# A change to a kernel

A Trainium2 kernel in raw Bass. Each change is traced through the code before it is run; then its result is given, and at the end why.

## The inputs

From the reference program:

~~~python
kernel_name = 'mk_conv_seq_d4_conv_nchw256_r2_3ae6a3'
~~~

The reference program's inputs, by name, type and shape:

~~~text
x: float32 [4, 128, 96, 96]
L0_conv_mag_w: float32 [128, 128]
L0_conv_mag_b: float32 [128]
L0_conv_phase_w: float32 [256, 256]
L0_conv_phase_b: float32 [256]
L0_conv_mag_gamma: float32 [128]
L0_conv_mag_beta: float32 [128]
L0_conv_mag_mean: float32 [128]
L0_conv_mag_var: float32 [128]
L0_conv_phase_gamma: float32 [256]
L0_conv_phase_beta: float32 [256]
L0_conv_phase_mean: float32 [256]
L0_conv_phase_var: float32 [256]
L0_conv_alpha: float32 [1]
L1_conv_cv1_w: float32 [64, 128]
L1_conv_cv1_b: float32 [64]
L1_conv_scale_w: float32 [1, 64, 1, 1]
L1_conv_in_proj_w: float32 [128, 64]
L1_conv_conv_w: float32 [64, 1, 3, 3]
L1_conv_conv_b: float32 [64]
L1_conv_x_proj_w: float32 [4, 10, 64]
L1_conv_dt_w: float32 [4, 64, 8]
L1_conv_dt_b: float32 [4, 64]
L1_conv_A_logs: float32 [256, 1]
L1_conv_Ds: float32 [256]
L1_conv_ln_g: float32 [64]
L1_conv_ln_b: float32 [64]
L1_conv_out_proj_w: float32 [64, 64]
L1_conv_cv2_w: float32 [128, 64]
L1_conv_cv2_b: float32 [128]
L2_conv_cpe1_w: float32 [128, 1, 3, 3]
L2_conv_cpe1_b: float32 [128]
L2_conv_n1_g: float32 [128]
L2_conv_n1_b: float32 [128]
L2_conv_inproj_w: float32 [128, 128]
L2_conv_inproj_b: float32 [128]
L2_conv_actproj_w: float32 [128, 128]
L2_conv_actproj_b: float32 [128]
L2_conv_dwc_w: float32 [128, 1, 3, 3]
L2_conv_dwc_b: float32 [128]
L2_conv_qk_w: float32 [128, 256]
L2_conv_qk_b: float32 [256]
L2_conv_lepe_w: float32 [128, 1, 3, 3]
L2_conv_lepe_b: float32 [128]
L2_conv_outproj_w: float32 [128, 128]
L2_conv_outproj_b: float32 [128]
L2_conv_cpe2_w: float32 [128, 1, 3, 3]
L2_conv_cpe2_b: float32 [128]
L2_conv_n2_g: float32 [128]
L2_conv_n2_b: float32 [128]
L2_conv_fc1_w: float32 [128, 512]
L2_conv_fc1_b: float32 [512]
L2_conv_fc2_w: float32 [512, 128]
L2_conv_fc2_b: float32 [128]
L3_conv_weight: float32 [128, 128, 3, 3]
~~~

## The kernel

This version passes the check below. Parts that the changes do not touch are left out, as marked.

~~~python
from contextlib import ExitStack
import numpy as np
import concourse.bass as bass
from concourse import mybir
F32 = mybir.dt.float32
BF16 = mybir.dt.bfloat16
ACT = mybir.ActivationFunctionType
ALU = mybir.AluOpType
ds = bass.ds
P = 128
CM = 64
ROWS = 8
# ... lines 13 to 18 stand in the diff
EPS = 1e-5
TAPS = [(0, 0), (0, -1), (0, 1), (-1, 0), (1, 0), (-1, -1), (-1, 1), (1, -1), (1, 1)]
VECTOR_TAPS = (1, 2, 3, 4, 5, 6)
CHAIN = 1 + len(VECTOR_TAPS)
HOST_COLS = ["mag_b", "mag_gamma", "mag_beta", "mag_mean", "mag_var", "ph_b", "ph_gamma", "ph_beta", "ph_mean", "ph_var",
             "alpha", "l1_dtb0", "l1_dtb1", "l1_A0", "l1_A1", "l1_gb", "l1_scale", "l1_cb", "l1_cv1b", "cv2_b",
             "cpe1_b", "n1_g", "n1_b", "in_b", "act_b", "dwc_b", "q_b", "lepe_b", "out_b", "cpe2_b", "n2_g", "n2_b",
             "fc2_b", "fc1_b", "taps", "l1taps", "l1_D"]
CHIP_COLS = ["fc1_o", "mag_s", "mag_o", "mag_ns", "mag_no", "ph_s", "ph_o", "ph_ns", "ph_no", "nalpha", "xz_b",
             "in_o", "act_o", "q_bs", "q_b1", "q_nb", "w3_s", "spare", "zero", "one", "part", "eps", "tiny", "Dsum", "root", "root2"]
def tap_column(tap):
    return 3 * (tap[0] + 1) + tap[1] + 1
def pipelined(eng, count, stages, unrolled=False):
    deepest = max(lag for lag, _ in stages)
    def step(t, parity, whole):
        for lag, stage in stages:
            if whole or 0 <= t - lag < count:
                stage(t - lag, (parity - lag) % 2)
    start = min(deepest + 1, count)
    pairs = 0 if unrolled else (count - 1 - start) // 2
    for t in range(start):
        step(t, t % 2, False)
    if pairs >= 2:
        with eng.Fori(0, pairs, 1) as k:
            for u in range(2):
                step(2 * k + (start + u), (start + u) % 2, True)
        start += 2 * pairs
    for t in range(start, count + deepest):
        step(t, t % 2, False)
# ... lines 48 to 65 left out
def overlapped(eng, count, runs, static=()):
    def blocks(t):
        return [[t - start - lag for lag, _ in stages] for start, stages in runs]
    def active(t):
        found = []
        for n, bs in enumerate(blocks(t)):
            if any(0 <= b < count for b in bs):
                if n in static or not all(1 <= b <= count - 2 for b in bs):
# ... lines 74 to 96 left out
def build(nc, t, out):
    B, _, S, _ = t["x"].shape
    NB = S // ROWS
    N = S * S
    BLK = ROWS * S
    HC = HALF * S
    SP = S + 2
# ... lines 104 to 109 left out
    def done(i, b):
        return i * NB + (b + (1 + CREDIT))
# ... lines 112 to 116 left out
    with ctx:
# ... lines 118 to 121 left out
        psum = ctx.enter_context(nc.psum_tensor("psum", [P, 8, BANK], F32))
        def pair(bank):
            return psum[:, bank:bank + 2, 0:HC]
        bu_flat = psum[:, 4:6, :].rearrange("p a c -> p (a c)")[:, 0:BLK]
        def rows_of(ap):
            return ap.rearrange("p a (r w) -> p a r w", w=S)
        R = [sb(f"region{k}", [P, REGION]) for k in range(4)]
# ... lines 129 to 132 left out
        def prow(k, b, dh=0, dw=0, rows=ROWS, skip=0):
            return padded(k)[:, ds(ROWS * b + (1 + dh + skip), rows), 1 + dw:1 + dw + S]
        work = sb("work", [P, 6 * BLK + 2 * REP])
        def tile(n):
            return work[:, n * BLK:(n + 1) * BLK]
        def region_tile(k, n):
            return R[k][:, n * BLK:(n + 1) * BLK]
        def halves(ap):
            return ap.rearrange("p (a c) -> p a c", a=2)
        def by_rows(ap):
            return ap.rearrange("p (a r w) -> p a r w", a=2, w=S)
# ... lines 144 to 147 left out
        ident = mat("ident")
        cen128 = mat("cen128")
        avg128 = mat("avg128")
        headmask = mat("headmask")
# ... lines 152 to 164 left out
        w_in, w_act, w_q, w_out = mat("w_in"), mat("w_act"), mat("w_q"), mat("w_out")
# ... lines 166 to 168 left out
        kmean = [mat(f"kmean{j}") for j in range(2)]
# ... lines 170 to 177 left out
        groups = {"fc1_b": 4, "taps": 36, "l1taps": 6, "l1_D": 4, "fc1_o": 4, "q_bs": 4, "q_b1": 2, "q_nb": 2}
# ... lines 179 to 184 left out
        def col(name, n=0, rows=slice(0, P)):
            return cols[rows, at[name] + n:at[name] + n + 1]
        def tap_weight(conv, tap):
            return col("taps", 9 * convs.index(conv) + tap_column(tap))
        def chain_tap(eng, i, conv, n, k, tile_of):
            def stage(b, p):
                tgt = by_row(tile_of(p))
                eng.wait_ge(tap_done[n - 1], tapped(i, b))
                eng.scalar_tensor_tensor(out=tgt, in0=prow(k, b, *TAPS[n]), scalar=tap_weight(conv, TAPS[n]), in1=tgt,
                                         op0=ALU.mult, op1=ALU.add).then_inc(tap_done[n], 1)
            return stage
        def chain_tile(p):
            return region_tile(0, p)
# ... lines 198 to 247 left out
        f1_bias = signal("f1_bias", "v")
        f1_min = signal("f1_min", "a")
        f1_exp = signal("f1_exp", "a")
        f1_vT = signal("f1_vT", "a")
# ... lines 252 to 259 left out
        kv_vec = sem("kv_vec")
        f2_q = signal("f2_q", "p")
        f2_min = signal("f2_min", "a")
        f2_exp = signal("f2_exp", "a")
        f2_phi = signal("f2_phi", "v")
        f2_qc = signal("f2_qc", "g")
        f2_qs = signal("f2_qs", "g")
# ... lines 267 to 275 left out
        f2_out = signal("f2_out", "p")
        f2_t2 = signal("f2_t2", "v")
# ... lines 278 to 376 left out
        def is_first(b):
            return isinstance(b, int) and b == 0
# ... lines 379 to 420 left out
        def _(sp):
# ... lines 422 to 446 left out
            def middle(i):
# ... lines 448 to 504 left out
                def load_ch_table(b, p):
                    sp.wait_ge(f2_qc, done(i, b - 2))
                    sp.wait_ge(f2_qs, done(i, b - 2))
# ... lines 508 to 523 left out
                pipelined(sp, NB - 2, [(0, lambda b, p: load_ch_table(b + 2, p)), (0, lambda b, p: load_shifted(b + 2, p))])
            pipelined(sp, NB, [(0, load_x(0))])
            with sp.Fori(0, B - 1, 1) as i:
                middle(i)
                pipelined(sp, NB, [(0, load_x(i + 1)), (1, store(i))])
            middle(B - 1)
            pipelined(sp, NB, [(0, store(B - 1))])
# ... lines 531 to 533 left out
        def _(g):
            credit(g, "g")
            g.wait_ge(ready, 1)
            def middle(i):
                def clear_frame(image, last=1):
                    g.memset(image[:, 0:1, :], 0.0)
                    g.memset(image[:, SP - last:SP, :], 0.0)
                    g.memset(image[:, 1:SP - last, 0:1], 0.0)
                    g.memset(image[:, 1:SP - last, SP - 1:SP], 0.0).then_inc(borders, 1)
                all_done(g, i - 1, *G_ALL)
                g.sem_inc(image_begun, 1)
                clear_frame(padded(3), last=2)
# ... lines 546 to 553 left out
                def add_y(sweep, b, p):
# ... lines 555 to 559 left out
                    g.tensor_tensor(y, y, tile(4 + p), ALU.add).then_inc(c["y"], 1)
# ... lines 561 to 564 left out
                pipelined(g, NB, [(0, gate)])
# ... lines 566 to 568 left out
                def turned(b, p):
# ... lines 570 to 572 left out
                    g.tensor_tensor(region_tile(3, 4 + p), tile(p), region_tile(3, 2 * p), ALU.mult).then_inc(f2_qc, 1)
                    g.tensor_tensor(region_tile(3, 6 + p), tile(p), region_tile(3, 2 * p + 1), ALU.mult).then_inc(f2_qs, 1)
# ... lines 575 to 577 left out
                pipelined(g, NB, [(2, turned), (3, ta)])
# ... lines 579 to 583 left out
        def _(a):
# ... lines 585 to 594 left out
            def relus(i):
                def stage(b, p):
# ... lines 597 to 599 left out
                    a.activation(low_pos[p], low, ACT.Relu, bias=col("mag_o"), scale=col("mag_s"))
                    a.activation(low_neg[p], low, ACT.Relu, bias=col("mag_no"), scale=col("mag_ns"))
                    a.activation(halves(hs_pos[p]), pair(0), ACT.Relu, bias=col("ph_o"), scale=col("ph_s"))
                    a.activation(halves(hs_neg[p]), pair(0), ACT.Relu, bias=col("ph_no"), scale=col("ph_ns"))\
                        .then_inc(l0_relu, 1)
                return stage
            def silu_z(i):
                def stage(b, p):
                    if is_first(b):
                        a.wait_ge(borders, i * 5 + 1)
                    a.wait_ge(a_mm, done(i, b))
                    for half, up in ((slice(0, CM), 0), (slice(CM, P), 1)):
                        a.activation(pad_rows(3, b, half, up=up), rows_of(pair(3))[0:CM], ACT.Identity,
                                     bias=col("xz_b", rows=slice(0, CM)))
                    a.activation(halves(flat(1, b)[CM:P]), pair(3)[CM:P], ACT.Silu, bias=col("xz_b", rows=slice(CM, P)))\
                        .then_inc(a_act, 1)
                return stage
            def scale_out(i, bank):
                def stage(b, p):
                    a.wait_ge(h_mm, done(i, b))
                    a.wait_ge(h_store[p], landed(i, b, p))
                    a.activation(halves(tile(p)), pair(bank(p)), ACT.Copy, scale=col("w3_s")).then_inc(h_scale, 1)
                return stage
            def conv_run(i):
                def silu_u(b, p):
                    a.wait_ge(b_mm, done(i, b))
                    a.activation(halves(flat(2, b)[0:CM]), pair(2 * p)[0:CM], ACT.Silu, bias=col("l1_cb", rows=slice(0, CM)))
                    turned = R[2][CM:P, 0:N].rearrange("p (w h) -> p h w", h=S)[:, ds(ROWS * b, ROWS), :]
                    a.activation(turned.rearrange("p (a r) w -> p a r w", a=2), rows_of(pair(2 * p))[CM:P], ACT.Silu,
                                 bias=col("l1_cb", rows=slice(CM, P))).then_inc(b_act, 1)
                return [(3, silu_u)]
            def middle(i, following_runs):
                def soft(sweep, b, p):
# ... lines 633 to 636 left out
                    a.activation(halves(tile(p)), pair(2 * p), ACT.Abs, bias=col(f"l1_dtb{sweep}")).then_inc(c["abs"], 1)
                    a.wait_ge(c["abs"], done(i, b))
                    a.activation(tile(p), tile(p), ACT.Exp, scale=-1.0).then_inc(c["exp"], 1)
                    a.activation(pair(2 * p), pair(2 * p), ACT.Relu, bias=col(f"l1_dtb{sweep}")).then_inc(c["relu"], 1)
                    a.wait_ge(c["exp"], done(i, b))
                    a.activation(tile(p), tile(p), ACT.Ln, bias=col("one")).then_inc(c["log"], 1)
                def decay(sweep, b, p):
                    c = c_sets[sweep]
                    a.wait_ge(c["step"], done(i, b))
                    if sweep == 0 or is_first(b) or (isinstance(b, int) and b == 1):
# ... lines 647 to 652 left out
                def turned(b, p):
                    a.wait_ge(d_yc, done(i, b - 2))
                    y = R[3][CM:P, 0:N].rearrange("p (w h) -> p h w", h=S)[:, ds(ROWS * b, ROWS), :]
                    a.activation(by_row(tile(4 + p))[CM:P], y, ACT.Copy).then_inc(d_turned, 1)
                def squares(b, p):
                    a.wait_ge(d_yc, done(i, b))
                    a.wait_ge(d_norm, done(i, b - 2))
                    a.activation(halves(tile(p)), pair(2 * p), ACT.Square).then_inc(d_sq, 1)
                def root(b, p):
                    a.wait_ge(d_var, done(i, b))
                    a.activation(halves(tile(p)), pair(4), ACT.Ln, bias=col("eps")).then_inc(d_log, 1)
# ... lines 664 to 667 left out
                norm_run = [(0, turned), (2, root), (1, squares)]
                def first_tap(b, p):
                    a.wait_ge(g_t, done(i, b - 2))
                    a.wait_ge(f2_t2, done(i, following(b)))
                    a.activation(by_row(chain_tile(p)), prow(1, b), ACT.Identity, scale=tap_weight("cpe2", TAPS[0]),
                                 bias=col("cpe2_b")).then_inc(tap_done[0], 1)
                def squares(b, p):
                    if is_first(b):
# ... lines 676 to 678 left out
                    a.activation(halves(tile(2 + p)), pair(2 + 2 * p), ACT.Square).then_inc(e1["sq"], 1)
                def root(b, p):
                    a.wait_ge(e1["var"], done(i, b))
                    a.activation(halves(tile(2 + p)), pair(6), ACT.Ln, bias=col("eps")).then_inc(e1["log"], 1)
                    a.wait_ge(e1["log"], done(i, b))
                    a.activation(tile(2 + p), tile(2 + p), ACT.Exp, scale=-0.5).then_inc(e1["rstd"], 1)
                def cpe1_centre(b, p):
                    if isinstance(b, int) and b < 2:
# ... lines 687 to 692 left out
                def silu_act(b, p):
                    a.wait_ge(e2_mm, done(i, b))
                    a.activation(halves(flat(2, b)), pair(0), ACT.Silu, bias=col("act_o")).then_inc(e2_act, 1)
# ... lines 696 to 698 left out
                def dwc_centre(b, p):
                    if is_first(b):
# ... lines 701 to 706 left out
                def stage(b, p):
                    a.wait_ge(e2_v, done(i, b))
                    a.wait_ge(f1_mm, done(i, b - 2))
                    a.activation(by_row(region_tile(3, p)), prow(0, b), ACT.Copy).then_inc(f1_stage, 1)
                def key_exp(b, p):
                    kin = token_psum(p)
                    if isinstance(b, int) and b < 2:
                        a.wait_ge(e2_v, done(i, NB - 2 + b))
                    a.wait_ge(f1_bias, done(i, b))
                    a.wait_ge(f1_kv, done(i, b - 2))
                    a.activation(tile(2 + p), tile(p), ACT.Relu, scale=-1.0).then_inc(f1_min, 1)
                    a.wait_ge(f1_min, done(i, b))
                    a.activation(tile(2 + p), tile(2 + p), ACT.Exp, scale=-1.0).then_inc(f1_exp, 1)
                    a.activation(by_tile(tile(4 + p)), kin[:, :, P:2 * P], ACT.Copy).then_inc(f1_vT, 1)
                overlapped(a, NB, [(0, norm_run), (NB + 1, cpe1_run), (2 * NB - 2, dwc_run),
                                   (3 * NB + 2, [(0, stage), (2, key_exp)])])
                def query_exp(b, p):
# ... lines 724 to 746 stand in the diff
                    a.activation(halves(tile(2 + p)), pair(2), ACT.Square).then_inc(g_sq, 1)
                def g_root(b, p):
                    a.preload_act_table_set("natural_log_exp_and_others")
                    a.wait_ge(g_var, done(i, b))
                    a.activation(halves(tile(2 + p)), pair(6), ACT.Ln, bias=col("eps")).then_inc(g_log, 1)
                    a.wait_ge(g_log, done(i, b))
                    a.activation(tile(2 + p), tile(2 + p), ACT.Exp, scale=-0.5).then_inc(g_rstd, 1)
                def gelu(j):
                    def stage(b, p):
                        a.wait_ge(g_fc1, steps(i, b, 4, 4 * CREDIT + j + 1))
                        a.activation(halves(tile(4 + j)), pair(0), ACT.Gelu, bias=col("fc1_o", j)).then_inc(g_gelu, 1)
                    return stage
                def sign(b, p):
                    a.wait_ge(g_x3, done(i, b))
                    a.activation(signs()[:, ds(ROWS * b + 1, ROWS), 1:1 + S],
                                 flat(3, b).rearrange("p (r w) -> p r w", w=S), ACT.Sign).then_inc(g_sign, 1)
# ... lines 763 to 771 left out
            pipelined(a, NB, [(0, scale_out(B - 1, lambda p: 5 * p))])
        @block.tensor
        def _(pe):
# ... lines 775 to 786 left out
            pe.matmul(psum[:, 3, 0:1], rhs_l1, col("l1_cv1b", rows=slice(0, CM)), start=True, stop=True)
            pe.matmul(psum[:, 3, 2:3], raw_in, col("n1_b"), start=True, stop=True)
            pe.matmul(psum[:, 3, 3:4], raw_act, col("n1_b"), start=True, stop=True)
            for j in range(4):
                last = pe.matmul(psum[:, 3, 4 + j:5 + j], raw_fc1[:, P * j:P * (j + 1)], col("n2_b"), start=True, stop=True)
            last.then_inc(setup_pe, 1)
            pe.wait_ge(ready, 1)
            def product(bank, terms):
                for s in range(2):
                    for n, (weights, moving) in enumerate(terms):
                        last = pe.matmul(psum[:, bank + s, 0:HC], weights[:, :], moving(s),
                                         start=(n == 0), stop=(n == len(terms) - 1))
                return last
            def flat_rows(k, b):
                return lambda s: R[k][:, ds(BLK * b + HC * s, HC)]
            def image_rows(k, b, dh=0, dw=0):
                return lambda s: prow(k, b, dh, dw, rows=HALF, skip=HALF * s)
            def static(ap):
                return lambda s: ap[:, HC * s:HC * (s + 1)]
            def shifted_taps(conv, bank, p, fresh):
                rows = shifted_rows(p).rearrange("p (j r w) -> p j r w", j=4, w=SP)
                for dw in range(3):
                    for j in range(4):
                        for s in range(2):
                            c0, half = P * dw + 32 * j, slice(CM * s, CM * s + CM)
                            last = pe.matmul(psum[32 * j:32 * j + 32, bank + s, 0:HC], shifted[conv][half, c0:c0 + 32],
                                             rows[half, j, :, dw:dw + S], start=(fresh and dw == 0), stop=(dw == 2))
                return last
            def l0(i):
                def stage(b, p):
                    pe.wait_ge(l0_high, done(i, b))
                    pe.wait_ge(l0_relu, done(i, b - 1))
                    product(0, [(ph_a, lambda s: high[p][:, 1 + HALF * s:1 + HALF * (s + 1), :]),
# ... lines 820 to 823 left out
            def xz(i):
                def stage(b, p):
                    pe.wait_ge(l0_out, done(i, b))
                    pe.wait_ge(a_act, done(i, b - 1))
                    product(3, [(w_xz, image_rows(0, b))]).then_inc(a_mm, 1)
                return stage
            def l3(i, bank, lag):
                def stage(b, p):
                    if is_first(b):
# ... lines 833 to 836 left out
                    for s in range(2):
                        for n, (dh, dw) in enumerate(TAPS):
                            k = tap_column((dh, dw))
                            last = pe.matmul(psum[:, bank(p) + s, 0:HC], w3[:, P * k:P * (k + 1)],
                                             signs()[:, ds(ROWS * b + (1 + dh + HALF * s), HALF), 1 + dw:1 + dw + S],
                                             start=(n == 0), stop=(n == 8))
                    last.then_inc(h_mm, 1)
                return stage
            def conv_run(i):
                def l1_conv(b, p):
                    if isinstance(b, int) and b < 2:
# ... lines 848 to 850 left out
                    for n in range(3):
                        for s in range(2):
                            half = slice(CM * s, CM * s + CM)
                            rows = padded(3)[half, ds(ROWS * b + (2 + (HALF - 1) * s), HALF), n:n + S]
                            pe.matmul(psum[:, 2 * p + s, 0:HC], lower[n][half, :], rows, start=(n == 0), stop=False)
                    pe.wait_ge(b_taps[2], done(i, b))
                    for s in range(2):
                        last = pe.matmul(psum[:, 2 * p + s, 0:HC], same_half[:, :], static(tile(6 + p))(s), start=False,
                                         stop=True)
                    last.then_inc(b_mm, 1)
                return [(3, l1_conv)]
            def middle(i, following_runs):
                def dt(sweep, b, p):
                    scanned(pe, i, sweep, "step", b, 2)
                    product(2 * p, [(w_dt[sweep], flat_rows(2, sweep_block(sweep, b)))]).then_inc(c_sets[sweep]["dt"], 1)
                def bc(sweep, b, p):
# ... lines 867 to 873 left out
                    product(6, [(w_C[sweep], flat_rows(2, sweep_block(sweep, b)))]).then_inc(c["C"], 1)
                all_done(pe, i, b_act)
                chained(pe, NB, [(3, bc), (0, dt)])
                def yc(b, p):
# ... lines 878 to 880 left out
                    product(2 * p, [(cen64, static(tile(4 + p)))]).then_inc(d_yc, 1)
                def var(b, p):
                    pe.wait_ge(d_sq, done(i, b))
                    pe.wait_ge(d_log, done(i, b - 1))
                    product(4, [(avg128, static(tile(p)))]).then_inc(d_var, 1)
                def l1_out(b, p):
                    pe.wait_ge(d_gate, done(i, b))
                    pe.wait_ge(d_out, done(i, b - 1))
                    product(6, [(w_l1out, flat_rows(1, b))]).then_inc(d_mm, 1)
                norm_run = [(4, l1_out), (2, var), (1, yc)]
                def convolve(b, p):
                    if is_first(b):
# ... lines 893 to 897 left out
                def centre(b, p):
                    pe.wait_ge(e1["t"], done(i, b))
                    pe.wait_ge(e1["tn"], done(i, b - 2))
                    product(2 + 2 * p, [(cen128, image_rows(1, b))]).then_inc(e1["yc"], 1)
                def var(b, p):
                    if is_first(b):
# ... lines 904 to 908 left out
                    product(6, [(avg128, static(tile(2 + p)))]).then_inc(e1["var"], 1)
                cpe1_run = [(1, convolve), (3, var), (2, centre)]
                def input_rows(b, p):
# ... lines 912 to 914 left out
                    product(6, [(w_in, flat_rows(2, b))]).then_inc(e2_in, 1)
                def act(b, p):
# ... lines 917 to 919 left out
                    product(0, [(w_act, flat_rows(2, b))]).then_inc(e2_mm, 1)
# ... lines 921 to 928 left out
                def keys(b, p):
                    kin = token_psum(p)
                    if isinstance(b, int) and b < 2:
                        pe.wait_ge(e2_ti, done(i, NB - 1))
                        pe.wait_ge(e2_sum, done(i, NB - 2 + b))
                    pe.wait_ge(f1_stage, done(i, b))
                    pe.wait_ge(f1_bias, done(i, b - 2))
                    pe.wait_ge(f1_vT, done(i, b - 2))
                    for n in range(NT):
                        tokens = region_tile(3, p)[:, P * n:P * (n + 1)]
# ... lines 939 to 945 stand in the diff
                    pe.wait_ge(f1_kc, done(i, b))
                    pe.wait_ge(f1_ks, done(i, b))
                    pe.sem_inc(f1_sum_begun, 1)
                    turned = kcs(p).rearrange("p n (w c) -> p n w c", w=2)
                    for n in range(NT):
                        first = isinstance(b, int) and b == 0 and n == 0
                        final = isinstance(b, int) and b == NB - 1 and n == NT - 1
                        for j in range(4):
                            last = pe.matmul(psum[32 * j:32 * j + 32, 0, 0:2 * 32],
                                             tile(4 + p)[:, P * n + 32 * j:P * n + 32 * j + 32],
                                             turned[:, n, :, 32 * j:32 * j + 32], start=first, stop=final)
                    for n in range(NT):
                        j = n % 4
                        first = isinstance(b, int) and b == 0 and n < 4
                        final = isinstance(b, int) and b == NB - 1 and n + 4 >= NT
                        last = pe.matmul(psum[32 * j:32 * j + 32, 1, 0:P], ones32[:, :],
                                         tile(2 + p)[:, P * n:P * (n + 1)], start=first, stop=final)
# ... lines 963 to 974 stand in the diff
                pe.matmul(psum[:, 0, 0:P], rotT[:, :], turned[:, P:2 * P], start=False, stop=True).then_inc(kv_pe, 1)
# ... lines 976 to 988 stand in the diff
                    for j in range(2):
                        last = pe.matmul(psum[:, 2 + j, 0:HC], kmean[j][:, :], static(tile(p))(j), start=True, stop=True)
                    last.then_inc(f2_den, 1)
                def attend(b, p):
                    pe.wait_ge(f2_qc, done(i, b))
                    pe.wait_ge(f2_qs, done(i, b))
                    pe.wait_ge(f2_lepe, done(i, b - 1))
                    pe.sem_inc(shift_begun, 1)
                    for which, weights in enumerate((kv, kv_rot)):
                        for j in range(2):
                            for s in range(2):
                                half = slice(CM * s, CM * s + CM)
                                last = pe.matmul(psum[CM * j:CM * j + CM, 4 + s, 0:HC], weights[half, CM * j:CM * j + CM],
                                                 static(region_tile(3, 4 + 2 * which + p)[half])(j), start=(which == 0),
                                                 stop=False)
                    last.then_inc(f2_num, 1)
                def convolve(b, p):
                    pe.wait_ge(v_shifted[p], i * (32 * NB) + (b * 32 + (64 - 32 * p)))
                    pe.sem_inc(shift_begun, 1)
                    shifted_taps("lepe", 4, p, False).then_inc(f2_conv, 1)
# ... lines 1009 to 1016 stand in the diff
                    product(2, [(cen128, flat_rows(3, b))]).then_inc(g_yc, 1)
                def g_variance(b, p):
                    pe.wait_ge(g_sq, done(i, b))
                    pe.wait_ge(g_log, done(i, b - 1))
                    product(6, [(avg128, static(tile(2 + p)))]).then_inc(g_var, 1)
# ... lines 1022 to 1027 stand in the diff
                    return stage
                def down(j):
                    def stage(b, p):
                        if j == 0:
                            pe.wait_ge(g_x3, done(i, b - 1))
                        pe.wait_ge(g_gelu, steps(i, b, 4, 4 * CREDIT + j + 1))
                        for s in range(2):
                            last = pe.matmul(psum[:, 4 + s, 0:HC], fc2[:, P * j:P * (j + 1)], static(tile(4 + j))(s),
                                             start=(j == 0), stop=(j == 3))
                        if j == 3:
                            last.then_inc(g_fc2, 1)
# ... lines 1039 to 1041 left out
                overlapped(pe, NB, [(0, mlp)] + following_runs, static=(2,))
            overlapped(pe, NB, [(0, [(3, xz(0)), (0, l0(0))]), (NB, conv_run(0))], static=(1,))
# ... lines 1044 to 1046 left out
            pipelined(pe, NB, [(0, l3(B - 1, lambda p: 5 * p, 2))])
        @block.vector
        def _(v):
# ... lines 1050 to 1062 left out
            v.memset(col("part"), 1.0 / 32)
# ... lines 1064 to 1067 left out
            link(v.tensor_scalar(cv2Ts, cv2T, col("l1_scale", rows=slice(0, CM)), None, ALU.mult))
            v.memset(col("spare"), 0.0).then_inc(setup_vec, 1)
            v.wait_ge(setup_act, 1)
            for name, root_name in (("mag", "root"), ("ph", "root2")):
                link(v.reciprocal(col(root_name), col(root_name)))
# ... lines 1073 to 1075 left out
                link(v.tensor_tensor(col(name + "_o"), col(name + "_o"), col(name + "_beta"), ALU.add))
# ... lines 1077 to 1082 left out
            for j in range(2):
                v.tensor_scalar(col("q_b1", j), col("q_bs", 2 * j), 1.0, None, ALU.add)
                v.tensor_scalar(col("q_nb", j), col("q_bs", 2 * j), -1.0, None, ALU.mult)
                v.memset(kmean[j][:, :], 0.0)
            for conv in ("cpe1", "cpe2"):
                v.tensor_scalar(tap_weight(conv, (0, 0)), tap_weight(conv, (0, 0)), 1.0, None, ALU.add)
            link(v.reduce_sum(col("Dsum"), cols[:, at["l1_D"]:at["l1_D"] + 4], mybir.AxisListType.X))
            link(v.tensor_tensor(shift_mask[:, :], ident[:, 0:32], ident[:, 32:64], ALU.add))
            link(v.tensor_tensor(shift_mask[:, :], shift_mask[:, :], ident[:, 64:96], ALU.add))
            link(v.tensor_tensor(shift_mask[:, :], shift_mask[:, :], ident[:, 96:128], ALU.add))
# ... lines 1093 to 1113 left out
            v.tensor_tensor(col("in_o"), psum[:, 3, 2:3], col("in_b"), ALU.add)
            v.tensor_tensor(col("act_o"), psum[:, 3, 3:4], col("act_b"), ALU.add)
            v.tensor_tensor(cols[:, at["fc1_o"]:at["fc1_o"] + 4], psum[:, 3, 4:8], cols[:, at["fc1_b"]:at["fc1_b"] + 4], ALU.add)
            link(v.memset(R[0][:, :], 0.0))
            v.sem_inc(ready, 1)
            def begin(i, over):
                def split(b, p):
                    xr = x_tile[p].rearrange("p (r w) -> p r w", w=S)
                    pairs = pair_sum[p].rearrange("p (r w) -> p r w", w=S // 2)
                    quads = quad_sum[p].rearrange("p (r w) -> p r w", w=S // 2)
                    wide = low_wide[p].rearrange("p (r w e) -> p r w e", w=S // 2, e=2)
                    wrows = low_wide[p].rearrange("p (r w) -> p r w", w=S)
                    v.wait_ge(x_in[p], landed(i, b, p))
                    v.tensor_tensor(pairs, xr[:, :, 0::2], xr[:, :, 1::2], ALU.add).then_inc(l0_steps, 1)
                    v.wait_ge(l0_steps, steps(i, b, 3, 1))
                    v.tensor_tensor(quads, pairs[:, 0::2, :], pairs[:, 1::2, :], ALU.add).then_inc(l0_steps, 1)
                    v.wait_ge(l0_steps, steps(i, b, 3, 2))
                    v.wait_ge(l0_mm, done(i, b - 2))
                    v.tensor_scalar(wide, quads.unsqueeze(3).broadcast_to((P, HALF, S // 2, 2)), 0.25, None, ALU.mult)\
                        .then_inc(l0_steps, 1)
                    v.wait_ge(l0_steps, steps(i, b, 3, 3))
                    v.tensor_tensor(high[p][:, 1:1 + ROWS, :].rearrange("p (r e) w -> p r e w", e=2),
                                    xr.rearrange("p (r e) w -> p r e w", e=2),
                                    wrows.unsqueeze(2).broadcast_to((P, HALF, 2, S)), ALU.subtract)
                    v.tensor_tensor(high[p][:, 0, :], xr[:, ROWS - 1, :], wrows[:, HALF - 1, :], ALU.subtract)\
                        .then_inc(l0_high, 1)
                def join(b, p):
                    lows = low_pos[p].rearrange("p (r w) -> p r w", w=S // 2)
# ... lines 1142 to 1144 left out
                    v.scalar_tensor_tensor(out=low_pos[p], in0=low_neg[p], scalar=col("nalpha"), in1=low_pos[p],
                                           op0=ALU.mult, op1=ALU.add).then_inc(l0_join, 1)
                    v.scalar_tensor_tensor(out=hs_pos[p], in0=hs_neg[p], scalar=col("nalpha"), in1=hs_pos[p],
                                           op0=ALU.mult, op1=ALU.add).then_inc(l0_join, 1)
                    v.wait_ge(l0_join, steps(i, b, 3, 1))
                    v.tensor_copy(out_low.rearrange("p (r w e) -> p r w e", w=S // 2, e=2),
                                  lows.unsqueeze(3).broadcast_to((P, HALF, S // 2, 2))).then_inc(l0_join, 1)
                    v.wait_ge(l0_join, steps(i, b, 3, 3))
                    v.tensor_tensor(prow(0, b).rearrange("p (r e) w -> p r e w", e=2),
                                    hs_pos[p].rearrange("p (r e w) -> p r e w", e=2, w=S),
                                    out_low.rearrange("p (r w) -> p r w", w=S).unsqueeze(2).broadcast_to((P, HALF, 2, S)),
                                    ALU.add).then_inc(l0_out, 1)
                return [(0, split), (2, join)]
            def conv_run(i):
                def first_tap(b, p):
                    if is_first(b):
# ... lines 1161 to 1165 left out
                def second_tap(b, p):
                    v.wait_ge(b_taps[0], done(i, b))
                    v.scalar_tensor_tensor(out=by_row(tile(4 + p)), in0=prow(3, b, -1, 0), scalar=col("l1taps", 1),
                                           in1=by_row(tile(p)), op0=ALU.mult, op1=ALU.add).then_inc(b_taps[1], 1)
                def third_tap(b, p):
                    v.wait_ge(b_taps[1], done(i, b))
                    v.wait_ge(b_mm, done(i, b - 2))
                    v.scalar_tensor_tensor(out=by_row(tile(6 + p)), in0=prow(3, b, -1, 1), scalar=col("l1taps", 2),
                                           in1=by_row(tile(4 + p)), op0=ALU.mult, op1=ALU.add).then_inc(b_taps[2], 1)
                return [(2, first_tap), (2, second_tap), (2, third_tap)]
            def middle(i, following_runs):
                def step_size(sweep, b, p):
# ... lines 1178 to 1180 left out
                    v.tensor_tensor(halves(tile(p)), halves(tile(p)), pair(2 * p), ALU.add).then_inc(c["step"], 1)
# ... lines 1182 to 1186 left out
                def scan(sweep, b, p):
# ... lines 1188 to 1191 left out
                    start = col("zero") if is_first(b) else tile(7 - p)[:, edge:edge + 1]
                    way = (lambda ap: ap) if sweep == 0 else (lambda ap: ap[:, ::-1])
                    v.tensor_tensor_scan(way(tile(6 + p)), way(tile(4 + p)), way(bu_flat), initial=start,
                                         op0=ALU.mult, op1=ALU.add).then_inc(c["h"], 1)
                def outputs(sweep, b, p):
# ... lines 1197 to 1200 left out
                    v.tensor_tensor(halves(y), halves(tile(6 + p)), pair(6), ALU.mult).then_inc(c["hc"], 1)
                chained(v, NB, [(3, input_term), (3, scan), (3, outputs), (1, step_size)])
                def rows(b, p):
                    if is_first(b):
                        all_done(v, i, c_sets[1]["y"])
                    v.wait_ge(d_yc, done(i, b - 2))
                    v.scalar_tensor_tensor(out=tile(4 + p)[0:CM], in0=flat(2, b)[0:CM], scalar=col("Dsum", rows=slice(0, CM)),
                                           in1=flat(3, b)[0:CM], op0=ALU.mult, op1=ALU.add).then_inc(d_rows, 1)
                def normalise(b, p):
                    v.wait_ge(d_rstd, done(i, b))
                    v.wait_ge(d_gate, done(i, b - 2))
                    v.tensor_tensor(halves(tile(2 + p)), halves(tile(p)), pair(2 * p), ALU.mult).then_inc(d_norm, 1)
                def residual(b, p):
                    v.wait_ge(d_mm, done(i, b))
                    for s in range(2):
                        x = prow(0, b, rows=HALF, skip=HALF * s)
                        last = v.scalar_tensor_tensor(out=x, in0=pair(6)[:, s].rearrange("p (r w) -> p r w", w=S),
                                                      scalar=col("cv2_b"), in1=x, op0=ALU.add, op1=ALU.add)
                    last.then_inc(d_out, 1)
                norm_run = [(5, residual), (3, normalise), (0, rows)]
                def add_taps(b, p):
                    v.wait_ge(side_taps, sided(i, "cpe1", b, 2))
                    v.wait_ge(e1["conv"], done(i, b))
                    v.tensor_tensor(prow(1, b).rearrange("p (a r) w -> p a r w", a=2), by_rows(tile(p)),
                                    rows_of(pair(0)), ALU.add).then_inc(e1["t"], 1)
                def normalise(b, p):
                    v.wait_ge(e1["rstd"], done(i, b))
                    v.tensor_tensor(halves(flat(2, b)), halves(tile(2 + p)), pair(2 + 2 * p), ALU.mult)\
                        .then_inc(e1["tn"], 1)
                def side_tap(conv, k, acc, n, centre):
                    def stage(b, p):
# ... lines 1232 to 1235 left out
                        v.scalar_tensor_tensor(out=by_row(tile(acc + p)), in0=prow(k, b, *TAPS[n]),
                                               scalar=tap_weight(conv, TAPS[n]), in1=by_row(tile(acc + p)),
                                               op0=ALU.mult, op1=ALU.add).then_inc(side_taps, 1)
# ... lines 1239 to 1241 left out
                cpe1_run = [(1, left), (1, right), (4, normalise), (1, add_taps)]
                def ti(b, p):
                    v.wait_ge(e2_in, done(i, b))
                    v.tensor_scalar(prow(3, b).rearrange("p (a r) w -> p a r w", a=2), rows_of(pair(6)), col("in_o"),
                                    None, ALU.add).then_inc(e2_ti, 1)
                def add_taps(b, p):
# ... lines 1248 to 1250 left out
                    v.tensor_tensor(halves(tile(2 + p)), halves(tile(p)), pair(4 - 2 * p), ALU.add)\
# ... lines 1252 to 1254 left out
                dwc_run = [(6, left), (6, right), (0, ti), (6, add_taps)]
                def key_in(b, p):
# ... lines 1257 to 1259 left out
                    v.tensor_tensor(by_tile(tile(p)), token_psum(p)[:, :, 0:P],
                                    kbias[:, :].unsqueeze(1).broadcast_to((P, NT, P)), ALU.add).then_inc(f1_bias, 1)
                def key_phi(b, p):
                    v.wait_ge(f1_exp, done(i, b))
                    v.scalar_tensor_tensor(out=tile(2 + p), in0=tile(p), scalar=1.0, in1=tile(2 + p), op0=ALU.add,
                                           op1=ALU.max).then_inc(f1_k, 1)
                def key_turned(b, p):
                    v.wait_ge(f1_k, done(i, b))
                    v.wait_ge(f1_tab[p], landed(i, b, p))
                    v.wait_ge(f1_kv, done(i, b - 2))
                    for which, given in enumerate((f1_kc, f1_ks)):
                        v.tensor_tensor(by_pairs(kcs(p)[:, :, P * which:P * (which + 1)]), by_pairs(by_tile(tile(2 + p))),
# ... lines 1272 to 1291 stand in the diff
                for j in range(2):
                    own = slice(CM * j, CM * j + CM)
                    for s in range(2):
                        last = v.scalar_tensor_tensor(out=kv[CM * s:CM * s + CM, own], in0=psum[own, 0, own], scalar=1.0 / N,
                                                      in1=headmask[own, own], op0=ALU.mult, op1=ALU.mult)
                last.then_inc(kv_vec, 1)
                v.wait_ge(kv_pe, i * 3 + 3)
                v.tensor_copy(kv_rot[:, :], psum[:, 1, 0:P]).then_inc(kv_vec, 1)
                def bank_tap(n):
                    def stage(b, p):
                        if n == 1:
                            v.wait_ge(f2_conv, done(i, b))
                        else:
                            v.wait_ge(side_taps, sided(i, "lepe", b, 1))
                        v.scalar_tensor_tensor(out=rows_of(pair(4)),
                                               in0=prow(0, b, *TAPS[n]).rearrange("p (a r) w -> p a r w", a=2),
                                               scalar=tap_weight("lepe", TAPS[n]), in1=rows_of(pair(4)),
                                               op0=ALU.mult, op1=ALU.add).then_inc(side_taps, 1)
                    return stage
                def add_taps(b, p):
                    v.wait_ge(side_taps, sided(i, "lepe", b, 2))
# ... lines 1313 to 1326 stand in the diff
                def residual2(b, p):
# ... lines 1328 to 1338 stand in the diff
                    v.scalar_tensor_tensor(out=acc, in0=prow(1, b, *TAPS[7]), scalar=tap_weight("cpe2", TAPS[7]), in1=acc,
                                           op0=ALU.mult, op1=ALU.add).then_inc(g_tap7, 1)
                def tap_8(b, p):
                    v.wait_ge(g_tap7, done(i, b))
                    v.scalar_tensor_tensor(out=by_row(flat(3, b)), in0=prow(1, b, *TAPS[8]),
                                           scalar=tap_weight("cpe2", TAPS[8]), in1=by_row(chain_tile(p)),
                                           op0=ALU.mult, op1=ALU.add).then_inc(g_t, 1)
                def g_normalise(b, p):
                    v.wait_ge(g_rstd, done(i, b))
                    v.tensor_tensor(halves(flat(2, b)), halves(tile(2 + p)), pair(2), ALU.mult).then_inc(g_tn, 1)
                def x3(b, p):
                    v.wait_ge(g_fc2, done(i, b))
                    v.scalar_tensor_tensor(out=halves(flat(3, b)), in0=pair(4), scalar=col("fc2_b"),
                                           in1=halves(flat(3, b)), op0=ALU.add, op1=ALU.add).then_inc(g_x3, 1)
# ... lines 1353 to 1359 left out
def constants(S):
# ... lines 1361 to 1368 left out
    half = np.zeros((2, P), f)
    half[0, :CM], half[1, CM:] = 1, 1
    out = {"c_ident": eye, "c_cen128": eye - f(1 / P), "c_avg128": np.full((P, P), 1 / P, f),
           "c_headmask": (c // (P // HEADS) == d // (P // HEADS)).astype(f), "c_rot": rot, "c_rotT": rot.T.copy(),
           "c_cen64": cen64, "c_e2": same_half, "c_half": half}
    k = P // 4
    theta = f(1) / (f(10000.0) ** (np.arange(k, dtype=f) / f(k))).astype(f)
    at = (np.arange(S, dtype=f)[:, None] * theta).astype(f)
    ang = np.concatenate([np.broadcast_to(at[:, None, :], (S, S, k)), np.broadcast_to(at[None, :, :], (S, S, k))], -1)
    nb, blk = S // ROWS, ROWS * S
# ... lines 1379 to 1433 left out
~~~

## The check

Each version is built for the chip and then run in the instruction-level simulator with its race detector on. The run must end, and the outputs must be finite and agree with the reference within bounds. A version can fail by a data race, a semaphore race, a deadlock, NaN or inf, wrong values, a read of memory that it has not written, or a refusal by the build. The simulator fills memory that was never written with NaN and refuses most reads of bytes that still belong to an earlier tile. The race detector takes semaphore waits and drains, with what follows from them, as order. Queue order serves between TensorE's matmuls and transposes, except in the row-tile case below; on another engine it does not order a compute instruction's write after an earlier compute instruction's read, whatever the distance. It also counts as data races, when nothing orders them, two engines on one PSUM bank and 32-partition quadrant, reads included; two matmuls from different row tiles of one tiling mode into one bank and quadrant; and two Pool instructions in which different Q7 cores both read or both write the same 16 partitions, the cores being counted from each operand's start partition. A wait on an engine's compute instruction covers its earlier compute instructions. Most reads of SBUF or PSUM bytes last written under another tensor's name are refused, padding included.

## Change 1, to the kernel above

~~~diff
--- before.py
+++ after.py
@@ -13,6 +13,7 @@
 HALF = ROWS // 2
 BANK = 512
 CREDIT = 3
+QUERY = 6
 AHEAD = 6
 HEADS = 8
 RANK = 8
@@ -724,23 +725,27 @@
                     a.wait_ge(f2_q, done(i, b))
                     a.wait_ge(f2_phi, done(i, b - 2))
                     for j in range(2):
-                        last = a.activation(region_tile(3, 8 + p)[:, HC * j:HC * (j + 1)], psum[:, j, 0:HC], ACT.Relu,
+                        last = a.activation(region_tile(3, 8 + p)[:, HC * j:HC * (j + 1)], psum[:, QUERY + j, 0:HC], ACT.Relu,
                                             scale=-1.0, bias=col("q_nb", j))
                     last.then_inc(f2_min, 1)
                     a.wait_ge(f2_min, done(i, b))
                     a.activation(region_tile(3, 8 + p), region_tile(3, 8 + p), ACT.Exp, scale=-1.0).then_inc(f2_exp, 1)
+                def next_query_exp(b, p):
+                    if not (isinstance(b, int) and b == NB - 1):
+                        query_exp(b + 1, 1 - p)
                 def reciprocal(b, p):
                     a.wait_ge(f2_den, done(i, b))
                     a.activation(pair(2), pair(2), ACT.Ln, bias=col("tiny")).then_inc(f2_log, 1)
                     a.wait_ge(f2_log, done(i, b))
                     a.activation(pair(2), pair(2), ACT.Exp, scale=-1.0).then_inc(f2_z, 1)
+                query_exp(0, 0)
                 all_done(a, i, f1_kv)
                 a.preload_act_table_set("natural_log_exp_and_others")
                 def lepe_centre(b, p):
                     a.wait_ge(f2_lepe, done(i, b - 2))
                     a.activation(by_row(tile(4 + p)), prow(0, b), ACT.Identity, scale=tap_weight("lepe", TAPS[0]),
                                  bias=col("lepe_b")).then_inc(f2_centre, 1)
-                pipelined(a, NB, [(3, lepe_centre), (0, query_exp), (1, reciprocal)])
+                pipelined(a, NB, [(2, lepe_centre), (0, next_query_exp), (0, reciprocal)])
                 def g_squares(b, p):
                     a.wait_ge(g_yc, done(i, b))
                     a.wait_ge(g_tn, done(i, b - 2))
@@ -939,7 +944,18 @@
                         pe.matmul(kin[:, n, 0:P], tokens, w_k[:, :], start=True, stop=True)
                         last = pe.transpose(kin[:, n, P:2 * P], tokens, ident[:, :])
                     last.then_inc(f1_mm, 1)
+                def query(b, p):
+                    pe.wait_ge(f2_phi, done(i, b - 1))
+                    for j in range(2):
+                        for s in range(2):
+                            last = pe.matmul(psum[CM * s:CM * s + CM, QUERY + j, 0:HC], w_q[:, CM * j:CM * j + CM],
+                                             image_rows(0, b)(s), start=True, stop=True)
+                    last.then_inc(f2_q, 1)
                 def kv_sum(b, p):
+                    if isinstance(b, int) and b == NB - 1:
+                        pe.wait_ge(f1_bias, done(i, NB - 2))
+                        pe.wait_ge(f1_vT, done(i, NB - 2))
+                        query(0, 0)
                     if is_first(b):
                         pe.wait_ge(e2_act, done(i, NB - 1))
                     pe.wait_ge(f1_vT, done(i, b))
@@ -963,12 +979,12 @@
                     last.then_inc(f1_kv, 1)
                 overlapped(pe, NB, [(0, norm_run), (NB + 1, cpe1_run), (2 * NB - 2, dwc_run),
                                     (3 * NB + 2, [(4, kv_sum), (1, keys)])], static=(1, 2))
-                acc = region_tile(3, 8)
-                turned = region_tile(3, 9)
+                acc = region_tile(3, 4)
+                turned = region_tile(3, 5)
                 pe.wait_ge(kv_vec, i * 4 + 1)
-                pe.matmul(psum[:, 7, 0:P], acc[:, 0:P], ident[:, :], start=True, stop=True)
-                pe.matmul(psum[:, 7, P:2 * P], acc[:, P:2 * P], ident[:, :], start=True, stop=True)
-                pe.matmul(psum[:, 6, 300:301], region_tile(3, 8)[:, 2 * P:3 * P], col("part"), start=True, stop=True)\
+                pe.matmul(psum[:, 5, 0:P], acc[:, 0:P], ident[:, :], start=True, stop=True)
+                pe.matmul(psum[:, 5, P:2 * P], acc[:, P:2 * P], ident[:, :], start=True, stop=True)
+                pe.matmul(psum[:, 4, 300:301], acc[:, 2 * P:3 * P], col("part"), start=True, stop=True)\
                     .then_inc(kv_pe, 1)
                 pe.wait_ge(kv_vec, i * 4 + 2)
                 pe.matmul(psum[:, 0, 0:P], ident[:, :], turned[:, 0:P], start=True, stop=False)
@@ -976,13 +992,9 @@
                 pe.wait_ge(kv_vec, i * 4 + 3)
                 pe.matmul(psum[:, 1, 0:P], rot[:, :], kv[:, :], start=True, stop=True).then_inc(kv_pe, 1)
                 pe.wait_ge(kv_vec, i * 4 + 4)
-                def query(b, p):
-                    pe.wait_ge(f2_phi, done(i, b - 1))
-                    for j in range(2):
-                        for s in range(2):
-                            last = pe.matmul(psum[CM * s:CM * s + CM, j, 0:HC], w_q[:, CM * j:CM * j + CM],
-                                             image_rows(0, b)(s), start=True, stop=True)
-                    last.then_inc(f2_q, 1)
+                def next_query(b, p):
+                    if not (isinstance(b, int) and b == NB - 1):
+                        query(b + 1, 1 - p)
                 def denominator(b, p):
                     pe.wait_ge(f2_phi, done(i, b))
                     pe.wait_ge(f2_phiz, done(i, b - 1))
@@ -1009,8 +1021,8 @@
                 def project(b, p):
                     pe.wait_ge(f2_ta, done(i, b))
                     pe.wait_ge(f2_t2, done(i, b - 1))
-                    product(6, [(w_out, static(tile(2 + p)))]).then_inc(f2_out, 1)
-                pipelined(pe, NB, [(3, attend), (3, convolve), (4, project), (0, query), (1, denominator)], unrolled=True)
+                    product(0, [(w_out, static(tile(2 + p)))]).then_inc(f2_out, 1)
+                pipelined(pe, NB, [(2, attend), (2, convolve), (3, project), (0, next_query), (0, denominator)], unrolled=True)
                 def g_centre(b, p):
                     pe.wait_ge(g_t, done(i, b))
                     pe.wait_ge(g_tn, done(i, b - 1))
@@ -1022,6 +1034,8 @@
                 def up(j):
                     def stage(b, p):
                         if j == 0:
+                            if is_first(b):
+                                pe.wait_ge(f2_t2, done(i, NB - 1))
                             pe.wait_ge(g_tn, done(i, b))
                         pe.wait_ge(g_gelu, steps(i, b, 4, 4 * CREDIT + j))
                         product(0, [(fc1[:, P * j:P * (j + 1)], flat_rows(2, b))]).then_inc(g_fc1, 1)
@@ -1272,20 +1286,32 @@
                                         tok_table(p, which), ALU.mult).then_inc(given, 1)
                 overlapped(v, NB, [(0, norm_run), (NB + 1, cpe1_run), (2 * NB - 2, dwc_run),
                                    (3 * NB + 2, [(3, key_phi), (2, key_in), (3, key_turned)])])
+                def query_phi(b, p):
+                    v.wait_ge(f2_exp, done(i, b))
+                    v.wait_ge(f2_qs, done(i, b - 2))
+                    for j in range(2):
+                        half = slice(HC * j, HC * (j + 1))
+                        last = v.scalar_tensor_tensor(out=tile(p)[:, half], in0=psum[:, QUERY + j, 0:HC], scalar=col("q_b1", j),
+                                                      in1=region_tile(3, 8 + p)[:, half], op0=ALU.add, op1=ALU.max)
+                    last.then_inc(f2_phi, 1)
+                def next_query_phi(b, p):
+                    if not (isinstance(b, int) and b == NB - 1):
+                        query_phi(b + 1, 1 - p)
                 all_done(v, i, f1_kv)
                 heads = headmask[:, :].rearrange("p (j c) -> p j c", j=4)
                 for which in range(2):
                     compact = psum[:, 0, 32 * which:32 * which + 32].unsqueeze(1).broadcast_to((P, 4, 32))
-                    v.tensor_tensor(region_tile(3, 8)[:, P * which:P * (which + 1)].rearrange("p (j c) -> p j c", j=4),
+                    v.tensor_tensor(region_tile(3, 4)[:, P * which:P * (which + 1)].rearrange("p (j c) -> p j c", j=4),
                                            compact, heads, ALU.mult)
-                v.tensor_copy(region_tile(3, 8)[:, 2 * P:3 * P], psum[:, 1, 0:P]).then_inc(kv_vec, 1)
+                v.tensor_copy(region_tile(3, 4)[:, 2 * P:3 * P], psum[:, 1, 0:P]).then_inc(kv_vec, 1)
+                query_phi(0, 0)
                 v.wait_ge(kv_pe, i * 3 + 1)
-                v.tensor_copy(region_tile(3, 9)[:, 0:2 * P], psum[:, 7, 0:2 * P])
+                v.tensor_copy(region_tile(3, 5)[:, 0:2 * P], psum[:, 5, 0:2 * P])
                 for j in range(2):
                     own = slice(CM * j, CM * j + CM)
                     for s in range(2):
                         half = slice(CM * s, CM * s + CM)
-                        last = v.tensor_scalar(kmean[j][half, half], headmask[own, own], psum[own, 6, 300:301], 1.0 / N,
+                        last = v.tensor_scalar(kmean[j][half, half], headmask[own, own], psum[own, 4, 300:301], 1.0 / N,
                                                ALU.mult, ALU.mult)
                 last.then_inc(kv_vec, 1)
                 v.wait_ge(kv_pe, i * 3 + 2)
@@ -1313,14 +1339,6 @@
                     v.wait_ge(f2_centre, done(i, b))
                     v.wait_ge(f2_out, done(i, b - 2))
                     v.tensor_tensor(halves(tile(2 + p)), halves(tile(4 + p)), pair(4), ALU.add).then_inc(f2_lepe, 1)
-                def query_phi(b, p):
-                    v.wait_ge(f2_exp, done(i, b))
-                    v.wait_ge(f2_qs, done(i, b - 2))
-                    for j in range(2):
-                        half = slice(HC * j, HC * (j + 1))
-                        last = v.scalar_tensor_tensor(out=tile(p)[:, half], in0=psum[:, j, 0:HC], scalar=col("q_b1", j),
-                                                      in1=region_tile(3, 8 + p)[:, half], op0=ALU.add, op1=ALU.max)
-                    last.then_inc(f2_phi, 1)
                 def weigh(b, p):
                     v.wait_ge(f2_z, done(i, b))
                     v.tensor_tensor(halves(tile(p)), halves(tile(p)), pair(2), ALU.mult).then_inc(f2_phiz, 1)
@@ -1328,11 +1346,11 @@
                     v.wait_ge(f2_out, done(i, b))
                     for s in range(2):
                         x = prow(1, b, rows=HALF, skip=HALF * s)
-                        last = v.scalar_tensor_tensor(out=x, in0=pair(6)[:, s].rearrange("p (r w) -> p r w", w=S),
+                        last = v.scalar_tensor_tensor(out=x, in0=pair(0)[:, s].rearrange("p (r w) -> p r w", w=S),
                                                       scalar=col("out_b"), in1=x, op0=ALU.add, op1=ALU.add)
                     last.then_inc(f2_t2, 1)
-                pipelined(v, NB, [(1, query_phi), (2, weigh), (3, bank_tap(1)), (3, bank_tap(2)), (3, add_taps),
-                                  (4, residual2)])
+                pipelined(v, NB, [(0, next_query_phi), (0, weigh), (1, bank_tap(1)), (1, bank_tap(2)), (1, add_taps),
+                                  (2, residual2)])
                 def tap_7(b, p):
                     acc = by_row(chain_tile(p))
                     v.wait_ge(tap_done[-1], tapped(i, b))
~~~

### Trace

1. The diff, in order.
- `QUERY = 6`: the query products move from banks 0,1 to 6,7.
- ScalarE: `query_exp(0, 0)` is hoisted above `all_done(a, i, f1_kv)`. `next_query_exp` handles b+1. The lags become 2, 0, 0.
- TensorE: `query` is defined earlier, and `query(0, 0)` runs inside `kv_sum` at NB-1 behind two waits.
- The kv epilogue moves from banks 7,6 to 5,4, and `acc`/`turned` move from region 3 tiles 8,9 to 4,5.
- `project` moves to banks 0,1, with lags 2, 2, 3, 0, 0. `up(0)` gains a wait on `f2_t2`.
- VectorE: `query_phi(0, 0)` runs between the acc writes and `kv_pe`. `residual2` reads `pair(0)`. The lags are 0, 0, 1, 1, 1, 2.

2. Which token bank does `query(0, 0)` overwrite? `token_psum` is among the left-out lines. `keys` for b<2 waits `e2_ti` (banks 6,7) and `e2_sum` of `NB - 2 + b`, whose bank pair is `pair(4 - 2 * p)`. With NB even, b=0 is thus tied to pair 4 and b=1 to pair 2. This fits parity 0 in the upper banks and parity 1 in the lower ones. The last parity-0 block is NB-2, and its two PSUM readers are `key_in` (`f1_bias`) and the vT copy (`f1_vT`). The new code waits for exactly those two at NB-2. On the printed evidence banks 6,7 are free. The map itself is not printed.

3. Inputs of the early query: it reads `prow(0, 0)` and `w_q`. ScalarE's `stage` waits `e2_v` before `f1_stage`, and `keys` waits `f1_stage`, so image 0 is ordered before the query. The wait `f2_phi >= done(i, -1)` = i·NB+3 is the previous image's full count with credit. It is met.

4. Could the hoist deadlock? ScalarE waits `f2_q >= done(i, 0)`. TensorE issues that query after `f1_bias` and `f1_vT` of NB-2, which VectorE and ScalarE issue inside their overlapped runs, before the hoisted calls. VectorE's `query_phi(0, 0)` needs `f2_exp(0)`, whose producer on ScalarE does not wait for anything in the kv epilogue. No cycle forms.

5. Does `query_exp(0, 0)` writing region 3 tile 8 hit live f1 data, now that it precedes `all_done`? `f2_q(0)` covers every earlier TensorE instruction, including `kv_sum(NB-2)`, which waited `f1_kc` and `f1_ks` of NB-2. Parity-0 data is therefore dead. Only parity-1 `kcs` or table data at tile 8 would be live. `kcs(p)` and `tok_table` are in left-out lines, so nothing printed shows an overlap.

6. `acc` in tile 4, `turned` in tile 5: VectorE writes them after `all_done(v, i, f1_kv)`, so kv_sum's reads are over. `GpSimd` later writes tile 4+p in `turned`. Could that overtake TensorE's reads, since `f2_phi(0)` is now early? The first wait of that function is left out. `weigh` rewrites `tile(p)` in place and waits only `f2_z`, while of these two only `query_phi` waits `f2_qs`. That structure fits a wait on `f2_phiz`. `f2_phiz(0)` follows `denominator(0)`, which TensorE issues after `kv_vec` i·4+4. By then both scratch tiles have been consumed.

7. Banks 4,5 in the epilogue: TensorE writes them after `kv_vec` +1. The last token readers were covered by `f1_vT(NB-1)` and by `f1_kc(NB-1)` behind `f1_bias`. VectorE reads them after `kv_pe` +1. `attend(0)` writes banks 4,5 after `kv_vec` +4, so the reads of bank 5 and of `psum[own, 4, 300:301]` are complete. During the epilogue ScalarE touches only banks 6,7, and VectorE's query read comes after `f2_exp`. No bank collision arises.

8. `query_phi(0, 0)` writes tile 0. Its f1 readers, `key_exp` and `key_phi`, precede `f1_kv` through `f1_k` and `f1_exp`. It is clear.

9. First trips of the new loop. TensorE t=0: `query(1)` waits `f2_phi(0)`, then `denominator(0)` runs. ScalarE t=0: `query_exp(1)`, `reciprocal(0)`. VectorE t=0: `query_phi(1)` needs `f2_exp(1)`, `weigh(0)` needs `f2_z(0)`. At t=1 VectorE reaches `bank_tap(1)` of block 0, needing `f2_conv(0)`, which TensorE issues first at t=2. TensorE's t=1 needs `f2_phi(1)` (VectorE t=0) and `f2_phiz(0)` (VectorE t=0). Then `add_taps(0)` needs `f2_centre(0)`, at ScalarE t=2, behind `reciprocal(1)`. That needs `f2_den(1)`, which is available. It advances.

10. A middle trip, VectorE step t: `query_phi(t+1)` needs `f2_q(t+1)` (TensorE step t) and `f2_qs(t-1)`, fed by `weigh(t-1)`. `add_taps(t-1)` needs `f2_conv(t-1)`, TensorE t+1, whose `attend` waits `f2_lepe(t-2)`, VectorE t-1. `residual2(t-2)` needs `f2_out(t-2)`, `project` at TensorE t+1, behind `f2_t2(t-3)` from VectorE t-1 and `f2_ta(t-2)`. GpSimd's `ta(t-2)` follows its `turned(t-1)`, fed by VectorE t-1. TensorE reaches `query(t+2)` only after these. No cycle.

11. Buffers inside the loop: `query(t+1)` rewrites banks 6,7 after `f2_phi(t)`, which covers the ScalarE read through `f2_exp`. `query_phi(t+1)` rewrites `tile(1-p)` after `f2_qs(t-1)`; `denominator(t-1)` was ordered by `f2_phiz`. Tile 8+(1-p) is guarded by `f2_phi(t-1)`.

12. The last trip: the guard needs b to be a Python int at NB-1. In `pipelined`, start=3 and pairs=(NB-4)//2, so rolled steps end at t ≤ NB-2. NB-1 is unrolled, and `next_*` stops there. TensorE is unrolled throughout. In `overlapped`, `active` tests `1 <= b <= count - 2`, so NB-1 is not in its interior and `kv_sum` sees an int. `f2_q`, `f2_exp` and `f2_phi` each still get NB increments, 1 + (NB-1).

13. `project` in banks 0,1: their last VectorE read is the `kv_rot` copy, covered by `kv_vec` +4. At the end, `up(0)` for the first block waits `f2_t2(NB-1)`, covering `residual2`'s reads of `pair(0)`. `g_variance` writes banks 6,7 behind `g_sq`, which follows `g_yc` and `g_t`. `g_t` is a VectorE signal later than every `query_phi`, so both engines' reads are past.

14. Legality: the outputs are 64-partition column tiles at 0 and 64, HC columns in one bank, with the same shapes as before. Semaphore counts for `kv_pe` and `kv_vec` are unchanged, at three and four per image.

15. Weighing: the riskiest new access is the early query into banks 6,7, closed by `pe.wait_ge(f1_bias, done(i, NB - 2))` and its `f1_vT` twin. The early write to tile 8 depends on unseen layout lines. No printed line gives a fault, so the forecast is a pass.

Verdict before the run: it passes the check (chance of passing: 77 in 100).

### Result

The version passed the check.

## Why change 1 passed

A near version failed with a data race:

~~~text
PsumBankConflict: PSUM bank conflict (core 0): PE WRITE(psum) and the earlier DVE READ(psum) both use PSUM bank 6, partitions 0-31, and nothing orders them: the earlier instruction is DVE instruction #556 and engine PE is only synchronized with DVE instructions through #555.
[cut]
~~~

From that version to this one:

~~~diff
--- before.py
+++ after.py
@@ -1022,5 +1022,5 @@
                     pe.wait_ge(f2_ta, done(i, b))
                     pe.wait_ge(f2_t2, done(i, b - 1))
-                    product(6, [(w_out, static(tile(2 + p)))]).then_inc(f2_out, 1)
+                    product(0, [(w_out, static(tile(2 + p)))]).then_inc(f2_out, 1)
                 pipelined(pe, NB, [(2, attend), (2, convolve), (3, project), (0, next_query), (0, denominator)], unrolled=True)
                 def g_centre(b, p):
@@ -1035,4 +1035,6 @@
                     def stage(b, p):
                         if j == 0:
+                            if is_first(b):
+                                pe.wait_ge(f2_t2, done(i, NB - 1))
                             pe.wait_ge(g_tn, done(i, b))
                         pe.wait_ge(g_gelu, steps(i, b, 4, 4 * CREDIT + j))
@@ -1345,5 +1347,5 @@
                     for s in range(2):
                         x = prow(1, b, rows=HALF, skip=HALF * s)
-                        last = v.scalar_tensor_tensor(out=x, in0=pair(6)[:, s].rearrange("p (r w) -> p r w", w=S),
+                        last = v.scalar_tensor_tensor(out=x, in0=pair(0)[:, s].rearrange("p (r w) -> p r w", w=S),
                                                       scalar=col("out_b"), in1=x, op0=ALU.add, op1=ALU.add)
                     last.then_inc(f2_t2, 1)
~~~

The riskiest sharing is inside the query loop. In one TensorE step `project(t-3)` is followed by `next_query(t)`, which runs `query(t+1)` into banks 6 and 7 behind only `f2_phi(t)`. VectorE signals `f2_phi(t)` in its step t-1, before it issues `residual2(t-3)` in that same step.

The near version had `product(6, ...)` in `project` and `pair(6)` in `residual2`. `query(t+1)` could then overwrite bank 6 while `residual2(t-3)` still read it. In the other direction, `project(t-3)` had no printed wait for `query_phi(t)`, whose bank 6 input was already issued. The message reports a PE write against DVE read #556 with order only through #555. It does not name the pair. The adjacent numbers fit the second, at t=3: `project(0)` waits for `f2_ta(0)`, which follows `f2_lepe(0)`, which the last VectorE instruction of step 1 signals, and the next VectorE instruction is the bank 6 read of `query_phi(3)`.

Here `product(0, ...)` and `pair(0)` move the projection to banks 0 and 1, away from the query banks. Each reuse is guarded by its own wait: `pe.wait_ge(f2_t2, done(i, b - 1))` for the projection, and `pe.wait_ge(f2_phi, done(i, b - 1))` for the query. The first `up(0)` also writes banks 0 and 1, and `pe.wait_ge(f2_t2, done(i, NB - 1))` covers the last `residual2`.

The deciding rule, from the check and the PSUM page of the Trainium skill, is that two engines on one bank and quadrant need ordering, even when one only reads.

The trace in hindsight. The forecast was right. Steps 11 and 13 decided it: the first orders query reuse of banks 6 and 7 by `f2_phi`, the second covers `project` in banks 0 and 1 up to the first `up(0)`. The guard between successive projections appears only in step 10, as a deadlock item. The trace never set `project` against `query`, the sharing that broke the near version, and step 15 ranked the early query first instead. 

Steps 2, 5 and 6 rested on left-out lines: the map of `token_psum`, the layout of `kcs` and `tok_table`, and the first wait of the GpSimd `turned`. The passing run found no fault in these places for this simulated case; it does not print the layouts. A run on a chip is not run.

To carry over. When a pipelined loop is reordered so that one stage runs a block ahead, check each PSUM bank that two stages share: the later writer must be ordered behind the other stage's reader, as by a wait that covers its read directly or through other signals, or the stages need separate banks up to the next phase's first write.
